# A change to a kernel

A Trainium2 kernel in raw Bass. Each change is traced through the code before it is run; then its result is given, and at the end why.

## The inputs

From the reference program:

~~~python
kernel_name = 'mk_xattn_seq_d1_seqx_r4_1e6724'
~~~

The reference program's inputs, by name, type and shape:

~~~text
x: float32 [4, 1024, 256]
ctx_1024: float32 [4, 77, 256]
mask_BxSxS2_ik1: int32 [4, 1024, 77]
L0_xattn_W_Q: float32 [256, 256]
L0_xattn_W_K: float32 [256, 256]
L0_xattn_W_V: float32 [256, 256]
L0_xattn_W_O: float32 [256, 256]
L0_xattn_gamma: float32 [256]
L0_xattn_beta: float32 [256]
~~~

## The kernel

This version passes the check below. Parts that the changes do not touch are left out, as marked.

~~~python
from contextlib import ExitStack
import concourse.bass as bass
from concourse import mybir
F32 = mybir.dt.float32
F16 = mybir.dt.float16
I32 = mybir.dt.int32
ALU = mybir.AluOpType
ACT = mybir.ActivationFunctionType
AX = mybir.AxisListType
P = 128
BATCH = 4
SEQ = 1024
D = 256
HEADS = 16
DK = D // HEADS
KEYS = 77
EPS = 1e-5
BLOCK = 512
BLOCKS = BATCH * SEQ // BLOCK
PER_BATCH = BLOCKS // BATCH
TILES = BLOCK // P
HALVES = D // P
PER_HALF = HEADS // HALVES
PAIRS = HEADS // 2
STEPS = PAIRS
QUADS = HEADS // 4
CHUNKS = BLOCK // 32
Q_ROW = KEYS
# ... lines 29 to 31 left out
KSCALE = 1.0 / float(DK) ** 0.5
GROUPS = [(0, 6), (6, 12), (12, 16)]
UNITS = len(GROUPS) * TILES
# ... lines 35 to 43 stand in the diff
WARM_UP = 40
Y_RING = 4
R_RING = 3
# ... lines 47 to 65 stand in the diff
    with stack:
        def sb(name, shape, dt=F32):
            return stack.enter_context(nc.sbuf_tensor(name, shape, dt))
        def ps(name, shape, dt=F32):
            return stack.enter_context(nc.psum_tensor(name, shape, dt))
        def sem(name):
            return stack.enter_context(nc.semaphore(name))
        x_t = [sb(f"x_t{i}", [P, HALVES, BLOCK]) for i in range(X_RING)]
        mask_i = [sb(f"mask_i{i}", [KEYS, BLOCK], I32) for i in range(2)]
        wq_t, wk_t, wv_t, wo_t = (sb(f"w{c}_t", [P, HALVES, D]) for c in "qkvo")
        ctx_t = sb("ctx_t", [P, HALVES, BATCH * KEYS])
        gamma_sb = sb("gamma_sb", [P, D])
        beta_sb = sb("beta_sb", [P, D])
        ident16 = sb("ident16", [P, P], F16)
        ones16 = sb("ones16", [KEYS, P], F16)
        zeros16 = sb("zeros16", [P, P], F16)
        minus_half = sb("minus_half", [P, TILES])
        all_keys = sb("all_keys", [P, 1])
        k16 = sb("k16", [P, 2, HALVES, BATCH * KEYS], F16)
        kb_flat = sb("kb", [ROWS, HEADS * BATCH * KEYS], F16)
        kb_rows = kb_flat[:, :].rearrange("p (h c) -> p h c", h=HEADS)
        kb = kb_flat[:, :].rearrange("p (h b k) -> p h b k", h=HEADS, b=BATCH)
        v_all = sb("v_all", [KEYS, BATCH, HEADS, 32])
        eq16 = [sb(f"eq16_{i}", [KEYS, BLOCK], F16) for i in range(2)]
        not_full = [sb(f"not_full{i}", [P, BLOCK], F16) for i in range(2)]
        mask_t = [sb(f"mask_t{i}", [KEYS, BLOCK], F16) for i in range(2)]
        q32 = sb("q32", [P, HALVES, BLOCK])
        q16 = sb("q16", [P, HALVES, 2, BLOCK], F16)
        R = [sb(f"R{i}", [ROWS, HEADS, BLOCK], F16) for i in range(R_RING)]
        neg_max = sb("neg_max", [P, TILES, HEADS], F16)
        neg_max_t = sb("neg_max_t", [HEADS, BLOCK], F16)
        first_max_all = sb("first_max", [P, len(GROUPS), TILES, HEADS], F16)
        first_max = [first_max_all[:, g, :, :] for g in range(len(GROUPS))]
        first_max_t = [sb(f"first_max_t{g}", [HEADS, BLOCK], F16) for g in range(len(GROUPS))]
        probs = sb("probs", [KEYS, PAIRS, 2, BLOCK])
# ... lines 101 to 103 left out
        ctx_e = [sb(f"ctx_e{i}", [P, HALVES, BLOCK]) for i in range(2)]
        y = [sb(f"y{i}", [P, TILES, D]) for i in range(Y_RING)]
        bn = sb("bn", [P, TILES, 6])
        mean_var = sb("mean_var", [P, TILES, 2])
        var_eps = sb("var_eps", [P, TILES])
        neg_mean = sb("neg_mean", [P, TILES])
        rstd = sb("rstd", [P, TILES])
        shift = sb("shift", [P, TILES])
        bn_last = sb("bn_last", [P, TILES, 6])
        mean_var_last = sb("mean_var_last", [P, TILES, 2])
        var_eps_last = sb("var_eps_last", [P, TILES])
        rstd_last = sb("rstd_last", [P, TILES])
        warm_sb = sb("warm_sb", [P, 2])
        scores_ps = [ps(f"scores_ps{i}", [P, 2, BLOCK]) for i in range(2)]
        max_ps = [ps(f"max_ps{i}", [P, BLOCK]) for i in range(2)]
# ... lines 119 to 128 stand in the diff
        s_x = [sem(f"s_x{i}") for i in range(Y_RING)]
        s_y = [sem(f"s_y{i}") for i in range(Y_RING)]
# ... lines 131 to 137 stand in the diff
        s_R = [[sem(f"s_R{i}_{e}") for e in range(HALVES)] for i in range(R_RING)]
        max_done, max_reduced = sem("max_done"), sem("max_reduced")
        first_mask, warm = sem("first_mask"), sem("warm")
        first_zero, first_done, first_ready = sem("first_zero"), sem("first_done"), sem("first_ready")
        s_first = [sem(f"s_first{g}") for g in range(len(GROUPS))]
        nm_done, nm_ready, s_nm = sem("nm_done"), sem("nm_ready"), sem("s_nm")
        scores_done, exp_done = sem("scores_done"), sem("exp_done")
        pv_done, pv_turned = sem("pv_done"), sem("pv_turned")
        rden_ready, ctx_normed, ctx_e_ready = sem("rden_ready"), sem("ctx_normed"), sem("ctx_e_ready")
        out_done, out_ready = sem("out_done"), sem("out_ready")
        bn_ready, mv_ready = sem("bn_ready"), sem("mv_ready")
        ve_ready, rstd_ready, shift_ready = sem("ve_ready"), sem("rstd_ready"), sem("shift_ready")
        y_normed, y_gamma, y_beta = sem("y_normed"), sem("y_gamma"), sem("y_beta")
        last_added, last_scaled, last_shifted = sem("last_added"), sem("last_scaled"), sem("last_shifted")
        last_bn, last_mv, last_ve, last_rstd = sem("last_bn"), sem("last_mv"), sem("last_ve"), sem("last_rstd")
        PARTS = 3
        def q_rows(of, part, lo, hi):
            return of[Q_ROW + part:MAX_ROW:PARTS, lo:hi, :]
        x_rows = x.rearrange("b (m p t) d -> p (b m) t d", p=P, t=TILES)
        out_rows = out.rearrange("b (m p t) d -> p (b m) t d", p=P, t=TILES)
        block = stack.enter_context(nc.Block())
        N = BLOCKS
        @block.sync
        def _(sp):
            def load_xt(m):
                if m >= X_RING:
                    sp.wait_ge(q_done, HALVES * (m - X_RING + 1))
                sp.dma_start(x_t[m % X_RING][:, :, :], x_cols[m, :, :].rearrange("p (t q) -> p t q", t=HALVES)
                             ).then_inc(s_xt[m % X_RING], 16)
            def load_mask_i(m):
                if m >= 2:
                    sp.wait_ge(eq_ready, m - 1)
                sp.dma_start(mask_i[m % 2][:, :], mask_cols[m, :, :]).then_inc(s_mask[m % 2], 16)
            def load_x(m):
                if m >= Y_RING:
                    sp.wait_ge(s_y[m % Y_RING], 16 * (m // Y_RING))
                sp.dma_start(y[m % Y_RING][:, :, :], x_rows[:, m, :, :]).then_inc(s_x[m % Y_RING], 16)
            def free_R(m, e):
                if m >= R_RING:
                    sp.wait_ge(scores_done, PAIRS * (m - R_RING) + (e + 1) * PAIRS // HALVES)
            def load_mask(m, e):
                lo, hi = e * PER_HALF, (e + 1) * PER_HALF
                sp.wait_ge(mask_ready, m + 1)
                free_R(m, e)
                sp.dma_start(R[m % R_RING][0:KEYS, lo:hi, :],
                             mask_t[m % 2][:, :].unsqueeze(1).to_broadcast([KEYS, PER_HALF, BLOCK])
                             ).then_inc(s_R[m % R_RING][e], 16)
            def load_q(m, e):
                lo, hi = e * PER_HALF, (e + 1) * PER_HALF
                free_R(m, e)
                sp.wait_ge(q_high, HALVES * m + e + 1)
                for part in (0, 2):
# ... lines 190 to 202 stand in the diff
            load_mask_i(0)
            sp.dma_start(wk_t[:, :, :], w_k).then_inc(s_wk, 16)
            load_xt(0)
            load_mask_i(1)
            load_xt(1)
# ... lines 208 to 227 stand in the diff
            for n in range(N):
                if 1 <= n and n + 2 < N:
                    load_mask(n + 2, 1)
                    load_q(n + 2, 1)
                if n + 4 < N:
# ... lines 233 to 235 left out
                if n + 3 < N:
# ... lines 237 to 240 left out
            store_y(N - 3)
            store_y(N - 2)
            for half in range(2):
                sp.wait_ge(last_shifted, half + 1)
                sp.dma_start(out_rows[:, N - 1, 2 * half:2 * half + 2, :], y[(N - 1) % Y_RING][:, 2 * half:2 * half + 2, :]
                             ).then_inc(s_y[(N - 1) % Y_RING], 16)
            for i in range(Y_RING):
                uses = (N - 1 - i) // Y_RING + 1
                sp.wait_ge(s_y[i], 16 * (uses + (i == (N - 1) % Y_RING)))
        @block.gpsimd
        def _(pool):
            def eq(m):
                pool.wait_ge(s_mask[m % 2], 16 * (m // 2 + 1))
                pool.wait_ge(count_done, m - 1)
                pool.wait_ge(mask_ready, m - 1)
                nc.gpsimd.tensor_scalar(eq16[m % 2][:, :], mask_i[m % 2][:, :], 1.0, BIG, ALU.is_equal, ALU.mult
# ... lines 257 to 263 stand in the diff
                                        ).then_inc(mask_ready, 1)
            def q_lo(m, e):
                pool.wait_ge(q_high, HALVES * m + e + 1)
                nc.gpsimd.tensor_tensor(q16[:, e, 1, :], q32[:, e, :], q16[:, e, 0, :], ALU.subtract).then_inc(q_low, 1)
            def norm(m, t):
                v, u = t // 2, t % 2
                pool.wait_ge(rden_ready, QUADS * m + t + 1)
                if m > 0:
                    pool.wait_ge(ctx_e_ready, HALVES * (m - 1) + v + 1)
                nc.gpsimd.tensor_tensor(ctx_n[:, v, :, u * DK:(u + 1) * DK], ctx_q[:, t % 2, :, 0:DK],
                                        rden[:, t % 2, :].unsqueeze(2).to_broadcast([P, CHUNKS, DK]),
                                        ALU.mult).then_inc(ctx_normed, 1)
            def moments(m):
                pool.wait_ge(mv_ready, TILES * (m + 1))
# ... lines 278 to 280 left out
                nc.gpsimd.tensor_scalar(neg_mean[:, :], mean_var[:, :, 0], -1.0, None, ALU.mult).then_inc(ve_ready, 1)
# ... lines 282 to 284 left out
                nc.gpsimd.tensor_tensor(shift[:, :], rstd[:, :], neg_mean[:, :], ALU.mult).then_inc(shift_ready, 1)
            def times_gamma(m, half):
                rows = y[m % Y_RING][:, 2 * half:2 * half + 2, :]
# ... lines 288 to 290 left out
                nc.gpsimd.tensor_tensor(rows, rows, gamma_sb[:, :].unsqueeze(1).to_broadcast([P, 2, D]),
                                        ALU.mult).then_inc(y_gamma, 1)
            def plus_beta(m, half):
                rows = y[m % Y_RING][:, 2 * half:2 * half + 2, :]
                pool.wait_ge(y_gamma, 2 * m + half + 1)
                nc.gpsimd.tensor_tensor(rows, rows, beta_sb[:, :].unsqueeze(1).to_broadcast([P, 2, D]),
                                        ALU.add).then_inc(y_beta, 1)
            pool.memset(ones16[:, :], 1.0).then_inc(consts, 1)
            pool.memset(all_keys[:, :], KEYS * BIG).then_inc(consts, 1)
            pool.memset(zeros16[:, :], 0.0).then_inc(consts, 1)
            pool.wait_ge(consts, 3)
            pool.affine_select(out=ident16[:, :], in_=zeros16[:, :], compare_op=ALU.not_equal, fill=1.0,
# ... lines 303 to 306 left out
            pool.memset(v_all[:, :, :, DK:DK + 1], 1.0).then_inc(v_zero, 1)
            pool.wait_ge(v_zero, 2)
            pool.memset(first_max_all[:, :, :, :], 0.0).then_inc(first_zero, 1)
# ... lines 310 to 322 stand in the diff
                    mask_product(n + 3)
                if n >= 3:
                    plus_beta(n - 3, 0)
                if n + 3 < N:
                    q_lo(n + 3, 0)
                norm(n, 0)
                if n >= 3:
                    plus_beta(n - 3, 1)
                if n + 3 < N:
                    q_lo(n + 3, 1)
                if n >= 2:
                    moments(n - 2)
                norm(n, 1)
                if n + 4 < N:
                    eq(n + 4)
                norm(n, 2)
                if n >= 2:
                    times_gamma(n - 2, 0)
            times_gamma(N - 3, 1)
            norm(N - 1, 3)
            moments(N - 2)
            for half in range(2):
                plus_beta(N - 3, half)
            for half in range(2):
                times_gamma(N - 2, half)
            for half in range(2):
                two = slice(2 * half, 2 * half + 2)
                pool.wait_ge(last_ve, half + 1)
                nc.gpsimd.tensor_tensor(rstd_last[:, two], var_eps_last[:, two], minus_half[:, two], ALU.pow).then_inc(last_rstd, 1)
# ... lines 352 to 363 stand in the diff
                if m > 0:
                    act.wait_ge(s_R[(m - 1) % R_RING][e], loaded_R(m - 1))
# ... lines 366 to 372 stand in the diff
                nc.scalar.activation(v_all[:, 2 * i:2 * i + 2, :, 0:DK],
                                     (pv_ps, work_ps)[i][0:KEYS, :].rearrange("k (b h d) -> k b h d", b=2, d=DK),
                                     ACT.Copy).then_inc(v_ready, 1)
# ... lines 376 to 382 stand in the diff
                act.wait_ge(nm_done, m)
                if m > 1:
                    act.wait_ge(s_nm, 16 * (m - 1))
                nc.scalar.activation(neg_max_t[:, :], max16[0:HEADS, 0:BLOCK], ACT.Copy).then_inc(nm_ready, 1)
# ... lines 387 to 390 left out
            def exp(n, s):
# ... lines 392 to 394 left out
                nc.scalar.activation(probs[:, s, :, :], scores_ps[s % 2][0:KEYS, :, :], ACT.Exp).then_inc(exp_done, 1)
            def apply(m, t):
                if t == 0:
                    act.wait_ge(shift_ready, m + 1)
                done = nc.scalar.activation(y[m % Y_RING][:, t, :], y[m % Y_RING][:, t, :], ACT.Identity,
                                            bias=shift[:, t:t + 1], scale=rstd[:, t:t + 1])
                if t % 2 == 1:
                    done.then_inc(y_normed, 1)
            act.dma_start(ctx_t[:, :, :], ctx_cols).then_inc(s_ctx, 16)
            act.dma_start(wq_t[:, :, :], w_q).then_inc(s_wq, 16)
# ... lines 405 to 438 stand in the diff
                            apply(n - 2, t)
            for t in range(TILES):
                apply(N - 2, t)
        @block.vector
# ... lines 443 to 463 stand in the diff
                if m > 0:
                    dve.wait_ge(q_low, HALVES * (m - 1) + e + 1)
                nc.vector.tensor_tensor(q32[:, e, :], bank, not_full[m % 2][:, :], ALU.mult).then_inc(q_scaled, 1)
            def reduce_max(m, u):
                g, t = u // TILES, u % TILES
                lo, hi = GROUPS[g]
                dve.wait_ge(max_done, UNITS * m + u + 1)
                if m == 0 and u == 0:
                    dve.wait_ge(first_zero, 1)
                if u == 0 and m > 1:
                    dve.wait_ge(nm_done, m - 1)
                to = neg_max if m > 0 else first_max[g]
                nc.vector.tensor_reduce(to[:, t, lo:hi],
                                        max_ps[u % 2][:, 0:(hi - lo) * KEYS].rearrange("p (h k) -> p h k", k=KEYS),
                                        AX.X, ALU.max, negate=True).then_inc(max_reduced, 1)
            def turn(m, t):
# ... lines 480 to 482 left out
                nc.vector.transpose(ctx_q[:, t % 2, :, :], pv_ps[:, :]).then_inc(pv_turned, 1)
# ... lines 484 to 490 left out
            def residual(m, half):
                rows = y[m % Y_RING][:, 2 * half:2 * half + 2, :]
                dve.wait_ge(out_done, 2 * m + half + 1)
                dve.wait_ge(s_x[m % Y_RING], 16 * (m // Y_RING + 1))
                nc.vector.tensor_tensor(rows, work_ps[:, :].rearrange("p (t d) -> p t d", d=D), rows, ALU.add
                                        ).then_inc(out_ready, 1)
            def stats(m, half):
                dve.wait_ge(out_ready, 2 * m + half + 1)
                for t in (2 * half, 2 * half + 1):
                    nc.vector.bn_stats(bn[:, t, :], y[m % Y_RING][:, t, :]).then_inc(bn_ready, 1)
                if half == 0 and m > 0:
                    dve.wait_ge(ve_ready, 2 * m)
# ... lines 503 to 511 stand in the diff
                nc.vector.tensor_copy(R[0][0:KEYS, e * PER_HALF:(e + 1) * PER_HALF, :],
                                      mask_t[0][:, :].unsqueeze(1).to_broadcast([KEYS, PER_HALF, BLOCK])).then_inc(first_mask, 1)
# ... lines 514 to 549 stand in the diff
                    if s in (4, 6) and last:
                        residual(n - 1, s // 2 - 2)
                    for m, u in before:
                        reduce_max(m, u)
# ... lines 554 to 561 left out
                    if s in (5, 6) and last:
# ... lines 563 to 565 left out
                    for m, u in behind:
                        reduce_max(m, u)
            turn(N - 1, 3)
            turn_back(N - 1, 1)
            m, rows = N - 1, y[(N - 1) % Y_RING]
            dve.wait_ge(s_x[m % Y_RING], 16 * (m // Y_RING + 1))
            for half in range(2):
                two = slice(2 * half, 2 * half + 2)
                for t in (2 * half, 2 * half + 1):
                    dve.wait_ge(out_done, 2 * m + t + 1)
                    nc.vector.tensor_tensor(rows[:, t, :], last_ps[t], rows[:, t, :], ALU.add).then_inc(last_added, 1)
                for t in (2 * half, 2 * half + 1):
                    dve.wait_ge(last_added, t + 1)
                    nc.vector.bn_stats(bn_last[:, t, :], rows[:, t, :]).then_inc(last_bn, 1)
# ... lines 580 to 584 left out
            for t in range(TILES):
                nc.vector.scalar_tensor_tensor(out=rows[:, t, :], in0=rows[:, t, :], scalar=mean_var_last[:, t, 0:1],
                                               in1=gamma_sb[:, :], op0=ALU.subtract, op1=ALU.mult).then_inc(last_scaled, 1)
            for half in range(2):
                dve.wait_ge(last_rstd, half + 1)
                for t in (2 * half, 2 * half + 1):
                    dve.wait_ge(last_scaled, t + 1)
                    done = nc.vector.scalar_tensor_tensor(out=rows[:, t, :], in0=rows[:, t, :], scalar=rstd_last[:, t:t + 1],
                                                          in1=beta_sb[:, :], op0=ALU.mult, op1=ALU.add)
# ... lines 594 to 614 stand in the diff
                    last = nc.tensor.matmul(bank, wq_t[:, t, e * P:(e + 1) * P], x_t[m % X_RING][:, t, :],
                                            start=(t == 0), stop=(t == HALVES - 1))
                last.then_inc(q_done, 1)
            def max_unit(m, u):
                g, t = u // TILES, u % TILES
                lo, hi = GROUPS[g]
                if t == 0:
                    if m == 0:
# ... lines 623 to 628 stand in the diff
                    pe.wait_ge(nm_ready, m - 1)
                for h in range(lo, hi):
                    last = nc.tensor.matmul(max_ps[u % 2][:, (h - lo) * KEYS:(h - lo + 1) * KEYS],
                                            R[m % R_RING][0:MAX_ROW, h, t * P:(t + 1) * P], kb[0:MAX_ROW, h, m // PER_BATCH, :],
                                            start=True, stop=True)
                last.then_inc(max_done, 1)
# ... lines 635 to 641 stand in the diff
                for t in range(TILES):
                    last = nc.tensor.transpose(max16[0:HEADS, t * P:(t + 1) * P], neg_max[:, t, :], ident16[:, :])
                last.then_inc(nm_done, 1)
            def scores(n, s):
# ... lines 646 to 649 left out
                elif s == 0:
# ... lines 651 to 653 left out
                for i in range(2):
                    last = nc.tensor.matmul(scores_ps[s % 2][0:KEYS, i, :], kb[:, 2 * s + i, n // PER_BATCH, :],
                                            R[n % R_RING][:, 2 * s + i, :], start=True, stop=True)
                last.then_inc(scores_done, 1)
            def values(n, t):
# ... lines 659 to 661 left out
                for j in range(4):
                    last = nc.tensor.matmul(pv_ps[32 * j:32 * (j + 1), :], v_all[:, n // PER_BATCH, 4 * t + j, :],
                                            probs[:, 2 * t + j // 2, j % 2, :], start=True, stop=True)
                last.then_inc(pv_done, 1)
            def project_out(n, half):
                if half == 0:
                    pe.wait_ge(ctx_e_ready, HALVES * (n + 1))
                for i in range(2):
                    q0 = (2 * half + i) * P
                    for v in range(HALVES):
                        last = nc.tensor.matmul(work_ps[:, i * D:(i + 1) * D], ctx_e[n % 2][:, v, q0:q0 + P], wo_t[:, v, :],
                                                start=(v == 0), stop=(v == HALVES - 1))
                last.then_inc(out_done, 1)
            pe.wait_ge(consts, 3)
# ... lines 676 to 743 stand in the diff
                        if s == 3:
                            pe.wait_ge(q_scaled, HALVES * (n + 3) + 1)
# ... lines 746 to 751 stand in the diff
                                pe.wait_ge(out_ready, 2 * (n - 1))
                            project_out(n - 1, 0)
                        if s == 7:
                            pe.wait_ge(out_ready, 2 * (n - 1) + 1)
                            project_out(n - 1, 1)
                    if last_block and s in (3, 5):
# ... lines 758 to 764 stand in the diff
            n = N - 1
            values(n, 3)
            pe.wait_ge(exp_done, PAIRS * N)
            for v in range(HALVES):
                pe.wait_ge(ctx_e_ready, HALVES * n + v + 1)
                for t in range(TILES):
                    last = nc.tensor.matmul(last_ps[t], ctx_e[n % 2][:, v, t * P:(t + 1) * P], wo_t[:, v, :],
                                            start=(v == 0), stop=(v == HALVES - 1))
                    if v == 1:
                        last.then_inc(out_done, 1)
def kernel(**inputs):
# ... lines 776 to 784 left out
    by_d = np.arange(D).reshape(HALVES, PER_HALF, DK).transpose(0, 2, 1).reshape(-1)
    stacked = np.arange(D).reshape(HALVES, 2, 4, DK).transpose(0, 2, 1, 3).reshape(-1)
    laid = {
        "x": x,
        "x_cols": x.reshape(BLOCKS, P, TILES, HALVES, P).transpose(0, 4, 3, 2, 1).reshape(BLOCKS, P, HALVES * BLOCK),
# ... lines 790 to 807 left out
~~~

## The check

Each version is built for the chip and then run in the instruction-level simulator with its race detector on. The run must end, and the outputs must be finite and agree with the reference within bounds. A version can fail by a data race, a semaphore race, a deadlock, NaN or inf, wrong values, a read of memory that it has not written, or a refusal by the build. The simulator fills memory that was never written with NaN and refuses most reads of bytes that still belong to an earlier tile. The race detector takes semaphore waits and drains, with what follows from them, as order. Queue order serves between TensorE's matmuls and transposes, except in the row-tile case below; on another engine it does not order a compute instruction's write after an earlier compute instruction's read, whatever the distance. It also counts as data races, when nothing orders them, two engines on one PSUM bank and 32-partition quadrant, reads included; two matmuls from different row tiles of one tiling mode into one bank and quadrant; and two Pool instructions in which different Q7 cores both read or both write the same 16 partitions, the cores being counted from each operand's start partition. A wait on an engine's compute instruction covers its earlier compute instructions. Most reads of SBUF or PSUM bytes last written under another tensor's name are refused, padding included.

## Change 1, to the kernel above

~~~diff
--- before.py
+++ after.py
@@ -35,9 +35,14 @@
 HALVES_OF_GROUP = [(0,), (0, 1), (1,)]
 UNITS_EARLY = [0, 0, 0, 0, 0, 2, 2, 2]
 UNITS_LATE = [1, 2, 2, 1, 0, 0, 0, 0]
-UNITS_FIRST = [3, 3, 3, 3, 0, 0, 0, 0]
 EARLY = sum(UNITS_EARLY)
 NM_AT = 4
+OWN_FIRST = [2, 2, 0, 0, 0, 0, 0, 0]
+NEXT_FIRST = [0, 0, 3, 3, 3, 3, 0, 0]
+EARLY_FIRST = [0, 0, 0, 0, 0, 0, 2, 2]
+UNITS_SECOND = [2, 2, 2, 2, 0, 0, 0, 0]
+NM_FIRST = 5
+PAIR_KEYS = 2 * KEYS
 LOADS_R = 4
 FIRST_LOADS_R = 3
 X_RING = 2
@@ -47,19 +52,24 @@
 def loaded_R(m):
     loads = LOADS_R * (m // R_RING + 1)
     return 16 * (loads - LOADS_R + FIRST_LOADS_R if m % R_RING == 0 else loads)
+def nm_at(n):
+    return NM_FIRST if n == 0 else NM_AT
 def units_of_step(n, s):
-    if s <= NM_AT:
-        each, first = (UNITS_FIRST, 0) if n == 0 else (UNITS_LATE, EARLY)
-        m = n + 1
+    if n == 0:
+        rows = [(0, UNITS - sum(OWN_FIRST), OWN_FIRST), (1, 0, NEXT_FIRST), (2, 0, EARLY_FIRST)]
+    elif n == 1:
+        rows = [(2, sum(EARLY_FIRST), UNITS_SECOND), (3, 0, UNITS_EARLY)]
     else:
-        each, first, m = UNITS_EARLY, 0, n + 2
-    if m >= BLOCKS:
-        return []
-    u = first + sum(each[:s])
-    return [(m, u + i) for i in range(each[s])]
+        rows = [(n + 1, EARLY, UNITS_LATE), (n + 2, 0, UNITS_EARLY)]
+    return [(m, first + sum(each[:s]) + i) for m, first, each in rows if m < BLOCKS for i in range(each[s])]
 def split_units(n, s):
     units = units_of_step(n, s)
-    before = 0 if s == NM_AT + 1 else max(len(units) - 1, 1)
+    if s == nm_at(n) + 1:
+        before = 0
+    elif s == nm_at(n):
+        before = len(units)
+    else:
+        before = max(len(units) - 1, 1)
     return units[:before], units[before:]
 def cross_attention(nc, x, x_cols, ctx_cols, mask_cols, w_q, w_k, w_v, w_o, gamma, beta, out):
     stack = ExitStack()
@@ -119,10 +129,11 @@
         pv_ps = ps("pv_ps", [P, BLOCK])
         work_ps = ps("work_ps", [P, BLOCK])
         max16 = max_ps[0][:, :].bitcast(F16)
-        pv16, work16 = pv_ps[:, :].bitcast(F16), work_ps[:, :].bitcast(F16)
-        first_max_ps = [pv16, work16, work16]
-        count_ps = [work_ps, work_ps, pv_ps]
-        q_ps = [[scores_ps[m][:, e, :] for e in range(HALVES)] for m in (0, 1, 0)]
+        pv16 = pv_ps[:, :].bitcast(F16)
+        k_ps = [max_ps[0][:, 0:PAIR_KEYS], max_ps[1][:, 0:PAIR_KEYS],
+                work_ps[:, 0:PAIR_KEYS], work_ps[:, PAIR_KEYS:2 * PAIR_KEYS]]
+        k_second = work_ps[:, 0:2 * PAIR_KEYS].rearrange("p (e c) -> p e c", e=HALVES)
+        q_ps = [[scores_ps[m][:, e, :] for e in range(HALVES)] for m in (0, 1)]
         last_ps = [max_ps[0][:, 0:D], max_ps[1][:, 0:D], scores_ps[0][:, 0, 0:D], scores_ps[0][:, 1, 0:D]]
         s_wq, s_wk, s_wv, s_wo, s_ctx, s_gb = (sem(f"s_{c}") for c in ("wq", "wk", "wv", "wo", "ctx", "gb"))
         s_xt = [sem(f"s_xt{i}") for i in range(X_RING)]
@@ -131,7 +142,7 @@
         s_mask = [sem(f"s_mask{i}") for i in range(2)]
         consts, tail_ones, tail_mask = sem("consts"), sem("tail_ones"), sem("tail_mask")
         k_done, k_high, k_low = sem("k_done"), sem("k_high"), sem("k_low")
-        s_kb = [sem(f"s_kb{e}") for e in range(HALVES)]
+        s_kb = [[sem(f"s_kb{p}_{e}") for e in range(HALVES)] for p in range(2)]
         v_zero, v_done, v_ready = sem("v_zero"), sem("v_done"), sem("v_ready")
         eq_ready, count_done, nf_ready, mask_ready = sem("eq_ready"), sem("count_done"), sem("nf_ready"), sem("mask_ready")
         q_done, q_scaled, q_high, q_low = sem("q_done"), sem("q_scaled"), sem("q_high"), sem("q_low")
@@ -190,13 +201,14 @@
                     sp.dma_start(q_rows(R[m % R_RING], part, lo, hi), q16[:, e, 0, :]).then_inc(s_R[m % R_RING][e], 16)
                 sp.wait_ge(q_low, HALVES * m + e + 1)
                 sp.dma_start(q_rows(R[m % R_RING], 1, lo, hi), q16[:, e, 1, :]).then_inc(s_R[m % R_RING][e], 16)
-            def load_k(e):
+            def load_k(p, e):
                 lo, hi = e * PER_HALF, (e + 1) * PER_HALF
-                sp.wait_ge(k_high, e + 1)
+                pair = slice(p * PAIR_KEYS, (p + 1) * PAIR_KEYS)
+                sp.wait_ge(k_high, HALVES * p + e + 1)
                 for part in (0, 1):
-                    sp.dma_start(q_rows(kb_rows, part, lo, hi), k16[:, 0, e, :]).then_inc(s_kb[e], 16)
-                sp.wait_ge(k_low, e + 1)
-                sp.dma_start(q_rows(kb_rows, 2, lo, hi), k16[:, 1, e, :]).then_inc(s_kb[e], 16)
+                    sp.dma_start(q_rows(kb_rows, part, lo, hi)[:, :, pair], k16[:, 0, e, pair]).then_inc(s_kb[p][e], 16)
+                sp.wait_ge(k_low, HALVES * p + e + 1)
+                sp.dma_start(q_rows(kb_rows, 2, lo, hi)[:, :, pair], k16[:, 1, e, pair]).then_inc(s_kb[p][e], 16)
             def store_y(m):
                 sp.wait_ge(y_beta, 2 * (m + 1))
                 sp.dma_start(out_rows[:, m, :, :], y[m % Y_RING][:, :, :]).then_inc(s_y[m % Y_RING], 16)
@@ -208,20 +220,23 @@
             sp.wait_ge(consts, 1)
             sp.dma_start(kb_flat[MAX_ROW:ROWS, :].rearrange("p (n k) -> p n k", k=KEYS),
                          ones16[0:1, 0:KEYS].unsqueeze(1).to_broadcast([1, HEADS * BATCH, KEYS])).then_inc(tail_ones, 16)
-            load_k(0)
+            load_k(0, 0)
+            load_k(0, 1)
             load_q(0, 0)
-            load_k(1)
             load_q(0, 1)
             load_mask_i(2)
             load_mask(1, 0)
             load_mask(1, 1)
             load_xt(2)
             load_q(1, 0)
+            load_k(1, 0)
+            load_k(1, 1)
             load_q(1, 1)
             load_mask_i(3)
             load_xt(3)
             for e in range(HALVES):
                 load_mask(2, e)
+            for e in range(HALVES):
                 load_q(2, e)
             for w, to in ((gamma, gamma_sb), (beta, beta_sb)):
                 sp.dma_start(to[:, :], w.rearrange("(a d) -> a d", a=1).to_broadcast([P, D])).then_inc(s_gb, 16)
@@ -257,7 +272,9 @@
                                         ).then_inc(eq_ready, 1)
             def mask_product(m):
                 pool.wait_ge(nf_ready, m + 1)
-                if m > 2:
+                if m == 2:
+                    pool.wait_ge(first_mask, HALVES)
+                else:
                     for e in range(HALVES):
                         pool.wait_ge(s_R[(m - 2) % R_RING][e], loaded_R(m - 2))
                 nc.gpsimd.tensor_tensor(mask_t[m % 2][:, :], eq16[m % 2][:, :], not_full[m % 2][0:KEYS, :], ALU.mult
@@ -310,13 +327,22 @@
             pool.wait_ge(first_zero, 1)
             pool.memset(minus_half[:, :], -0.5).then_inc(consts, 1)
             pool.wait_ge(consts, 5)
-            for m in range(3):
-                for e in range(HALVES):
-                    q_lo(m, e)
+            q_lo(1, 0)
+            eq(2)
+            q_lo(1, 1)
+            mask_product(2)
             eq(3)
-            for n in range(N):
-                if n >= 1:
-                    norm(n - 1, 3)
+            q_lo(2, 0)
+            norm(0, 0)
+            q_lo(2, 1)
+            norm(0, 1)
+            mask_product(3)
+            q_lo(3, 0)
+            norm(0, 2)
+            eq(4)
+            q_lo(3, 1)
+            for n in range(1, N):
+                norm(n - 1, 3)
                 if n >= 3:
                     times_gamma(n - 3, 1)
                 if n + 3 < N:
@@ -352,12 +378,12 @@
                 plus_beta(N - 2, half)
         @block.scalar
         def _(act):
-            def nf(m, bank):
+            def nf(m):
                 act.wait_ge(count_done, m + 1)
                 if m >= 2:
                     act.wait_ge(q_scaled, HALVES * (m - 1))
                     act.wait_ge(mask_ready, m - 1)
-                nc.scalar.activation(not_full[m % 2][:, :], bank[:, :], ACT.Sign, bias=all_keys[:, :], scale=-1.0
+                nc.scalar.activation(not_full[m % 2][:, :], work_ps[:, :], ACT.Sign, bias=all_keys[:, :], scale=-1.0
                                      ).then_inc(nf_ready, 1)
             def q_hi(m, e):
                 act.wait_ge(q_scaled, HALVES * m + e + 1)
@@ -366,7 +392,11 @@
                 nc.scalar.activation(q16[:, e, 0, :], q32[:, e, :], ACT.Copy).then_inc(q_high, 1)
             def k_hi(e):
                 act.wait_ge(k_done, e + 1)
-                nc.scalar.activation(k16[:, 0, e, :], max_ps[e][:, 0:BATCH * KEYS], ACT.Copy, scale=KSCALE).then_inc(k_high, 1)
+                nc.scalar.activation(k16[:, 0, e, 0:PAIR_KEYS], k_ps[e], ACT.Copy, scale=KSCALE).then_inc(k_high, 1)
+            def k_hi_second():
+                act.wait_ge(k_done, 2 * HALVES)
+                nc.scalar.activation(k16[:, 0, :, PAIR_KEYS:2 * PAIR_KEYS], k_second, ACT.Copy, scale=KSCALE
+                                     ).then_inc(k_high, HALVES)
             def v_copy(i):
                 act.wait_ge(v_done, i + 1)
                 act.wait_ge(v_zero, 2)
@@ -376,7 +406,7 @@
             def turn_first_max(g):
                 lo, hi = GROUPS[g]
                 act.wait_ge(first_done, g + 1)
-                nc.scalar.activation(first_max_t[g][:, :], first_max_ps[g][0:HEADS, 0:BLOCK], ACT.Copy).then_inc(first_ready, 1)
+                nc.scalar.activation(first_max_t[g][:, :], pv16[0:HEADS, 0:BLOCK], ACT.Copy).then_inc(first_ready, 1)
                 act.wait_ge(first_ready, g + 1)
                 act.dma_start(R[0][MAX_ROW:ROWS, lo:hi, :], first_max_t[g][lo:hi, :]).then_inc(s_first[g], 16)
             def turn_max(m):
@@ -405,34 +435,41 @@
             act.wait_ge(consts, 2)
             nc.scalar.activation(warm_sb[:, 0:1], all_keys[:, :], ACT.Sign)
             act.dma_start(wv_t[:, :, :], w_v).then_inc(s_wv, 16)
-            nf(0, count_ps[0])
+            nf(0)
             k_hi(0)
+            k_hi(1)
             q_hi(0, 0)
-            k_hi(1)
             act.dma_start(wo_t[:, :, :], w_o).then_inc(s_wo, 16)
             q_hi(0, 1)
-            nf(1, count_ps[1])
+            nf(1)
             v_copy(0)
             q_hi(1, 0)
+            k_hi_second()
             turn_first_max(0)
+            v_copy(1)
             q_hi(1, 1)
-            v_copy(1)
+            nf(2)
             turn_first_max(1)
-            nf(2, count_ps[2])
-            q_hi(2, 0)
-            turn_first_max(2)
-            q_hi(2, 1)
             for n in range(N):
                 for s in range(STEPS):
                     exp(n, s)
-                    if n + 3 < N:
+                    if n == 0:
+                        if s == 1:
+                            turn_first_max(2)
+                        if s in (2, 4, 6):
+                            q_hi(2 + s // 6, s // 2 - 1 if s < 6 else 0)
+                        if s == 4:
+                            nf(3)
+                    elif n + 3 < N:
                         if s == 0:
-                            nf(n + 3, work_ps)
+                            if n == 1:
+                                q_hi(3, 1)
+                            nf(n + 3)
                         if s == 2:
                             q_hi(n + 3, 0)
                         if s == 4:
                             q_hi(n + 3, 1)
-                    if s == NM_AT and n + 1 < N:
+                    if s == nm_at(n) and n + 1 < N:
                         turn_max(n + 1)
                     if s in (6, 7) and n >= 2:
                         for t in (2 * (s - 6), 2 * (s - 6) + 1):
@@ -443,21 +480,24 @@
         def _(dve):
             def eq(m):
                 dve.wait_ge(s_mask[m % 2], 16 * (m // 2 + 1))
-                if m >= 2:
-                    dve.wait_ge(count_done, m - 1)
-                    dve.wait_ge(mask_ready, m - 1)
                 nc.vector.tensor_scalar(eq16[m % 2][:, :], mask_i[m % 2][:, :], 1.0, BIG, ALU.is_equal, ALU.mult
                                         ).then_inc(eq_ready, 1)
             def mask_product(m):
                 dve.wait_ge(nf_ready, m + 1)
-                if m >= 2:
-                    dve.wait_ge(first_mask, HALVES)
                 nc.vector.tensor_tensor(mask_t[m % 2][:, :], eq16[m % 2][:, :], not_full[m % 2][0:KEYS, :], ALU.mult
                                         ).then_inc(mask_ready, 1)
             def k_lo(e):
                 dve.wait_ge(k_high, e + 1)
-                nc.vector.scalar_tensor_tensor(out=k16[:, 1, e, :], in0=max_ps[e][:, 0:BATCH * KEYS], scalar=KSCALE,
-                                               in1=k16[:, 0, e, :], op0=ALU.mult, op1=ALU.subtract).then_inc(k_low, 1)
+                nc.vector.scalar_tensor_tensor(out=k16[:, 1, e, 0:PAIR_KEYS], in0=k_ps[e], scalar=KSCALE,
+                                               in1=k16[:, 0, e, 0:PAIR_KEYS], op0=ALU.mult, op1=ALU.subtract).then_inc(k_low, 1)
+            def k_lo_second():
+                pair = slice(PAIR_KEYS, 2 * PAIR_KEYS)
+                dve.wait_ge(k_high, 2 * HALVES)
+                nc.vector.scalar_tensor_tensor(out=k16[:, 1, :, pair], in0=k_second, scalar=KSCALE,
+                                               in1=k16[:, 0, :, pair], op0=ALU.mult, op1=ALU.subtract).then_inc(k_low, HALVES)
+            def q_lo(m, e):
+                dve.wait_ge(q_high, HALVES * m + e + 1)
+                nc.vector.tensor_tensor(q16[:, e, 1, :], q32[:, e, :], q16[:, e, 0, :], ALU.subtract).then_inc(q_low, 1)
             def q_scale(m, e, bank):
                 dve.wait_ge(q_done, HALVES * m + e + 1)
                 dve.wait_ge(nf_ready, m + 1)
@@ -503,9 +543,9 @@
                 for t in (2 * half, 2 * half + 1):
                     dve.wait_ge(bn_ready, TILES * m + t + 1)
                     nc.vector.bn_aggr(mean_var[:, t, :], bn[:, t, :]).then_inc(mv_ready, 1)
-            def copy_tail(lo, hi):
-                nc.vector.tensor_scalar(kb[0:KEYS, lo:hi, :, :].rearrange("p h b k -> p (h b) k"),
-                                        ident16[0:KEYS, 0:KEYS].unsqueeze(1).to_broadcast([KEYS, (hi - lo) * BATCH, KEYS]),
+            def copy_tail(p, lo, hi):
+                nc.vector.tensor_scalar(kb[0:KEYS, lo:hi, 2 * p:2 * p + 2, :],
+                                        ident16[0:KEYS, 0:KEYS].unsqueeze(1).unsqueeze(1).to_broadcast([KEYS, hi - lo, 2, KEYS]),
                                         -BIG, None, ALU.mult).then_inc(tail_mask, 1)
             def spread_mask(e):
                 dve.wait_ge(mask_ready, 1)
@@ -514,36 +554,44 @@
             nc.vector.memset(warm_sb[:, 1:2], 0.0)
             eq(0)
             dve.wait_ge(consts, 4)
-            copy_tail(0, 8)
+            copy_tail(0, 0, 8)
+            copy_tail(0, 8, 16)
             mask_product(0)
             k_lo(0)
+            k_lo(1)
             spread_mask(0)
+            spread_mask(1)
             q_scale(0, 0, q_ps[0][0])
-            k_lo(1)
             eq(1)
+            q_lo(0, 0)
             q_scale(0, 1, q_ps[0][1])
-            spread_mask(1)
-            copy_tail(8, 16)
+            q_lo(0, 1)
             mask_product(1)
-            for u in range(UNITS):
+            copy_tail(1, 0, 8)
+            q_scale(1, 0, q_ps[1][0])
+            k_lo_second()
+            for u in range(TILES):
                 reduce_max(0, u)
-                if u == 1:
-                    q_scale(1, 0, q_ps[1][0])
-                if u == 3:
-                    q_scale(1, 1, q_ps[1][1])
-                if u == 7:
-                    eq(2)
-                if u == 9:
-                    mask_product(2)
-            for e in range(HALVES):
-                q_scale(2, e, q_ps[2][e])
+            reduce_max(0, TILES)
+            reduce_max(0, TILES + 1)
+            q_scale(1, 1, q_ps[1][1])
+            reduce_max(0, TILES + 2)
+            reduce_max(0, TILES + 3)
             for n in range(N):
                 last = n == N - 1
                 for s in range(STEPS):
                     before, behind = split_units(n, s)
+                    if n == 0 and s in (2, 4):
+                        q_scale(2, s // 2 - 1, work_ps[:, :])
+                    if n == 0 and s == 6:
+                        q_scale(3, 0, work_ps[:, :])
+                    if n == 0 and s == 7:
+                        copy_tail(1, 8, 16)
+                    if n == 1 and s == 0:
+                        q_scale(3, 1, work_ps[:, :])
                     if s == 0 and n >= 2:
                         residual(n - 2, 1)
-                    if s in (2, 4) and n + 3 < N:
+                    if s in (2, 4) and 1 <= n and n + 3 < N:
                         q_scale(n + 3, s // 2 - 1, work_ps[:, :])
                     if s == 6 and n >= 1 and not last:
                         residual(n - 1, 0)
@@ -594,21 +642,22 @@
                 done.then_inc(last_shifted, 1)
         @block.tensor
         def _(pe):
-            def count(m, bank):
+            def count(m):
                 pe.wait_ge(eq_ready, m + 1)
-                nc.tensor.matmul(bank[:, :], ones16[:, :], eq16[m % 2][:, :], start=True, stop=True).then_inc(count_done, 1)
-            def project_k(e):
+                nc.tensor.matmul(work_ps[:, :], ones16[:, :], eq16[m % 2][:, :], start=True, stop=True).then_inc(count_done, 1)
+            def project_k(p, e):
                 for t in range(HALVES):
-                    last = nc.tensor.matmul(max_ps[e][:, 0:BATCH * KEYS], wk_t[:, t, e * P:(e + 1) * P], ctx_t[:, t, :],
+                    last = nc.tensor.matmul(k_ps[HALVES * p + e], wk_t[:, t, e * P:(e + 1) * P],
+                                            ctx_t[:, t, p * PAIR_KEYS:(p + 1) * PAIR_KEYS],
                                             start=(t == 0), stop=(t == HALVES - 1))
                 last.then_inc(k_done, 1)
-            def project_v(i):
-                for b in (2 * i, 2 * i + 1):
-                    for t in range(HALVES):
-                        last = nc.tensor.matmul((pv_ps, work_ps)[i][0:KEYS, (b % 2) * D:(b % 2 + 1) * D],
-                                                ctx_t[:, t, b * KEYS:(b + 1) * KEYS], wv_t[:, t, :],
-                                                start=(t == 0), stop=(t == HALVES - 1))
-                last.then_inc(v_done, 1)
+            def project_v(i, b):
+                for t in range(HALVES):
+                    last = nc.tensor.matmul((pv_ps, work_ps)[i][0:KEYS, b * D:(b + 1) * D],
+                                            ctx_t[:, t, (2 * i + b) * KEYS:(2 * i + b + 1) * KEYS], wv_t[:, t, :],
+                                            start=(t == 0), stop=(t == HALVES - 1))
+                if b == 1:
+                    last.then_inc(v_done, 1)
             def project_q(m, e, bank):
                 pe.wait_ge(s_xt[m % X_RING], 16 * (m // X_RING + 1))
                 for t in range(HALVES):
@@ -623,6 +672,10 @@
                         pe.wait_ge(first_mask, max(HALVES_OF_GROUP[g]) + 1)
                     for e in HALVES_OF_GROUP[g]:
                         pe.wait_ge(s_R[m % R_RING][e], loaded_R(m))
+                        if m == 0 or m == N // 2:
+                            pe.wait_ge(s_kb[m // (N // 2)][e], 48)
+                    if m == N // 2:
+                        pe.wait_ge(tail_mask, 4)
                 if UNITS * m + u >= 2:
                     pe.wait_ge(max_reduced, UNITS * m + u - 1)
                 if u == 0 and m > 1:
@@ -635,7 +688,7 @@
             def turn_first_max(g):
                 pe.wait_ge(max_reduced, TILES * (g + 1))
                 for t in range(TILES):
-                    last = nc.tensor.transpose(first_max_ps[g][0:HEADS, t * P:(t + 1) * P], first_max[g][:, t, :], ident16[:, :])
+                    last = nc.tensor.transpose(pv16[0:HEADS, t * P:(t + 1) * P], first_max[g][:, t, :], ident16[:, :])
                 last.then_inc(first_done, 1)
             def turn_max(m):
                 pe.wait_ge(max_reduced, UNITS * (m + 1))
@@ -676,68 +729,86 @@
             for _ in range(WARM_UP):
                 nc.tensor.matmul(q_ps[1][1][:, 0:P], zeros16[:, :], zeros16[:, :], start=True, stop=True)
             pe.wait_ge(consts, 4)
-            count(0, count_ps[0])
+            count(0)
             pe.wait_ge(s_wk, 16)
             pe.wait_ge(s_ctx, 16)
-            project_k(0)
+            project_k(0, 0)
+            project_k(0, 1)
             pe.wait_ge(s_wq, 16)
             project_q(0, 0, q_ps[0][0])
-            project_k(1)
             project_q(0, 1, q_ps[0][1])
             pe.wait_ge(nf_ready, 1)
-            count(1, count_ps[1])
+            count(1)
             pe.wait_ge(s_wv, 16)
-            project_v(0)
-            pe.wait_ge(s_kb[0], 48)
-            pe.wait_ge(tail_mask, 1)
+            project_v(0, 0)
+            project_v(0, 1)
+            project_q(1, 0, q_ps[1][0])
+            pe.wait_ge(nf_ready, 2)
+            project_k(1, 0)
+            project_k(1, 1)
+            pe.wait_ge(tail_mask, 2)
             pe.wait_ge(k_low, HALVES)
-            for u in range(UNITS):
-                if u == TILES:
-                    pe.wait_ge(s_kb[1], 48)
-                    pe.wait_ge(tail_mask, 2)
-                max_unit(0, u)
-                if u == 1:
-                    project_q(1, 0, q_ps[1][0])
-                if u == 3:
-                    pe.wait_ge(v_ready, 1)
-                    turn_first_max(0)
-                    project_q(1, 1, q_ps[1][1])
-                if u == 5:
-                    pe.wait_ge(nf_ready, 2)
-                    project_v(1)
-                if u == 7:
-                    pe.wait_ge(v_ready, 2)
-                    turn_first_max(1)
-                if u == 9:
-                    pe.wait_ge(first_ready, 1)
-                    count(2, count_ps[2])
-                    pe.wait_ge(q_scaled, HALVES)
-                    project_q(2, 0, q_ps[2][0])
-            pe.wait_ge(first_ready, 2)
-            turn_first_max(2)
-            project_q(2, 1, q_ps[2][1])
-            pe.wait_ge(q_scaled, 3 * HALVES)
-            pe.wait_ge(first_ready, 3)
-            pe.wait_ge(s_wo, 16)
+            max_unit(0, 0)
+            max_unit(0, 1)
+            pe.wait_ge(k_high, 2 * HALVES)
+            pe.wait_ge(k_low, 2 * HALVES)
+            project_v(1, 0)
+            max_unit(0, 2)
+            max_unit(0, 3)
+            project_v(1, 1)
+            pe.wait_ge(v_ready, 1)
+            turn_first_max(0)
+            max_unit(0, 4)
+            max_unit(0, 5)
+            project_q(1, 1, q_ps[1][1])
+            max_unit(0, 6)
+            max_unit(0, 7)
+            pe.wait_ge(v_ready, 2)
+            count(2)
+            pe.wait_ge(first_ready, 1)
+            turn_first_max(1)
+            pe.wait_ge(q_scaled, HALVES)
             pe.wait_ge(tail_ones, 16)
             for n in range(N):
                 last_block = n == N - 1
                 for s in range(STEPS):
                     before, behind = split_units(n, s)
+                    if n == 0 and s == 1:
+                        pe.wait_ge(q_scaled, 2 * HALVES)
                     scores(n, s)
                     for m, u in before:
                         max_unit(m, u)
+                    if n == 0:
+                        if s == 1:
+                            pe.wait_ge(nf_ready, 3)
+                            project_q(2, 0, work_ps[:, :])
+                        if s == 2:
+                            pe.wait_ge(first_ready, 2)
+                            turn_first_max(2)
+                            pe.wait_ge(first_ready, 3)
+                        if s == 3:
+                            pe.wait_ge(q_scaled, 2 * HALVES + 1)
+                            project_q(2, 1, work_ps[:, :])
+                        if s == 5:
+                            pe.wait_ge(nf_ready, 4)
+                            project_q(3, 0, work_ps[:, :])
+                        if s == 7:
+                            pe.wait_ge(q_scaled, 3 * HALVES + 1)
+                            project_q(3, 1, work_ps[:, :])
                     if s == 0 and n >= 1:
                         values(n - 1, 3)
                     if s in (2, 4, 6):
                         values(n, s // 2 - 1)
-                    if n + 3 < N:
+                    if n == 0 and s == 4:
+                        pe.wait_ge(q_scaled, 3 * HALVES)
+                        count(3)
+                    if 1 <= n and n + 3 < N:
                         if s == 0:
                             if n >= 2:
                                 pe.wait_ge(out_ready, 2 * (n - 1))
                             else:
-                                pe.wait_ge(nf_ready, n + 3)
-                            count(n + 3, work_ps)
+                                pe.wait_ge(q_scaled, 4 * HALVES)
+                            count(n + 3)
                         if s == 1:
                             pe.wait_ge(nf_ready, n + 4)
                             project_q(n + 3, 0, work_ps[:, :])
@@ -746,6 +817,8 @@
                             project_q(n + 3, 1, work_ps[:, :])
                     if n >= 1 and not last_block:
                         if s == 5:
+                            if n == 1:
+                                pe.wait_ge(s_wo, 16)
                             if n + 3 < N:
                                 pe.wait_ge(q_scaled, HALVES * (n + 4))
                             else:
@@ -758,7 +831,7 @@
                         half = (s - 3) // 2
                         pe.wait_ge(out_ready, 2 * (n - 1) + half)
                         project_out(n - 1, half)
-                    if s == NM_AT and n + 1 < N:
+                    if s == nm_at(n) and n + 1 < N:
                         turn_max(n + 1)
                     for m, u in behind:
                         max_unit(m, u)
~~~

### Trace

1. Hunks in order.
- Constants: `UNITS_FIRST` goes; `OWN_FIRST`, `NEXT_FIRST`, `EARLY_FIRST`, `UNITS_SECOND`, `NM_FIRST = 5`, `PAIR_KEYS = 154` come.
- `units_of_step`, `split_units`, `nm_at`: block 0 keeps four of its max units for steps 0 and 1.
- PSUM views: `k_ps`, `k_second` in `max_ps` and `work_ps`; all counts go to `work_ps`, all first-max turns to `pv16`.
- `s_kb` becomes 2 × 2.
- SP: `load_k(p, e)` per batch pair; new order.
- Pool: takes `eq(2)`, `mask_product(2)`; trip 0 unrolled; `q_lo(0, e)` leaves.
- ACT: `k_hi_second`; `turn_first_max(2)` after `exp(0, 1)`; `q_hi`, `nf(3)` moved.
- DVE: `k_lo_second`, `q_lo`, `copy_tail(p, lo, hi)`; new order.
- PE: `project_k(p, e)`, `project_v(i, b)`, new waits in `max_unit`, new prologue, new `n == 0` steps; `turn_first_max(2)` at `s == 2`.

2. Unit schedule. N = 8, UNITS = 12, STEPS = 8, EARLY = 6. For n = 0 the rows give: s0 (0,8),(0,9); s1 (0,10),(0,11); s2 (1,0..2); s3 (1,3..5); s4 (1,6..8); s5 (1,9..11); s6 (2,0),(2,1); s7 (2,2),(2,3). For n = 1: (2,4..11) over s0..s3, then (3,0..5) over s5..s7. For n = 2: (3,6..11), (4,0..5). The prologue issues (0,0..7) on PE and DVE. The units run in rising order with no gap, so `max_done` and `max_reduced` counts hold. With two units `before` is 1; at n = 0, s5 all three precede `turn_max(1)`, which needs `max_reduced` 24. Consistent.

3. K in PSUM. `k_ps[2]`, `k_ps[3]` are columns 0:154 and 154:308 of the one `work_ps` bank. The Trainium skill, "PSUM — Partial Sum Buffer", states that a group's first matmul clears the written-bits of the bank but not the data. `project_k(1, 0)` finishes its two matmuls before `project_k(1, 1)` starts, so the groups do not interleave. PE waits `nf_ready` 2 before overwriting count 1. ACT reads after `k_done` 4, DVE after `k_high` 4, and `project_v(1, 0)` waits `k_low` 4. `max_unit(0, 0)` reuses `max_ps[0]` behind `k_low` 2. `project_v(1, 0)` and `(1, 1)` have only `max_ps` matmuls between them. No fault here.

4. `kb` loads. Each `s_kb[p][e]` gets three DMAs, 48. `max_unit` waits `s_kb[m // 4][e]` at m = 0 and m = 4; batches 2 and 3 start at block 4, which matches pair 1. `tail_mask` 2 covers both pair-0 copies; `tail_mask` 4 arrives at DVE n = 0, s7, ahead of (4,0) at n = 2, s5.

5. The third first-max turn on PE and ACT. Could the two queues wait on each other?
PE order for n = 0: s0 `scores(0,0)`, (0,8), (0,9); s1 `scores(0,1)`, (0,10), `project_q(2,0)`, (0,11); s2 `scores(0,2)`, (1,0), then `pe.wait_ge(first_ready, 2)`, `turn_first_max(2)`, which raises `first_done` to 3.
ACT order: `exp(0,0)`, `exp(0,1)`, then `if s == 1: turn_first_max(2)` with `act.wait_ge(first_done, g + 1)`, that is 3, then `exp(0,2)`.
ACT therefore stands after `exp(0,1)` until PE is through `scores(0,2)`, (1,0) and the turn. `scores(0,2)` reuses `scores_ps[0]`, which needs `exp(0,0)` only, and that is done. Its heads are 4 and 5, group 0 of `GROUPS`, whose max row came with `s_first[0]` in the prologue. Heads 12 and up begin at s = 6. The waits of `scores` (lines 646 to 653) and `exp` (392 to 394) are left out. By data need no cycle arises at `scores(0,2)`.

6. `max_unit(1, 0)` at s2 waits `s_R[1][0]` at `loaded_R(1)` = 64: `load_mask(1,0)` and three DMAs of `load_q(1,0)`. These need `mask_ready` 2 (DVE prologue), `q_high` 3 (ACT prologue), `q_low` 3 (first Pool `q_lo(1, 0)`). It waits `max_reduced` 11. DVE order: s0 reduces (0,8),(0,9), s1 (0,10),(0,11), with `turn` lines left out. `turn_first_max(2)` on PE needs `max_reduced` 12, met at DVE s1. The chain completes.

7. After the turn PE waits `first_ready` 3, so ACT's read of `pv16` ends before `values(0, 0)` writes `pv_ps`. `values(0,0)` needs `exp(0,1)`, done. Earlier turns: turn 0 waits `v_ready` 1, turn 1 `first_ready` 1, turn 2 `first_ready` 2. The `pv_ps` bank is ordered throughout.

8. `work_ps` through block 0. `count(2)` waits `v_ready` 2; `project_q(2,0)` `nf_ready` 3; `project_q(2,1)` `q_scaled` 5; `count(3)` `q_scaled` 6; `project_q(3,0)` `nf_ready` 4; `project_q(3,1)` `q_scaled` 7; `count(4)` `q_scaled` 8; each names the last reader. `q_scale(2,0)` waits `q_low` 3 and `q_done` 5, both available. `q_scale(2,1)` at DVE s4 waits `q_done` 6 from PE s3. At PE s4 `count(3)` precedes the behind unit (1,8); DVE s4 runs `q_scale(2,1)` first. Fine.

9. ACT at n = 0: s2 `q_hi(2,0)`, s4 `q_hi(2,1)` and `nf(3)`, s5 `turn_max(1)`, s6 `q_hi(3,0)`; n = 1, s0 `q_hi(3,1)`, `nf(4)`. `q_hi(2,0)` waits `s_R[1][0]` 64. `q_hi(2,1)` waits `s_R[1][1]` 64. `q_hi(3,0)` waits `s_R[2][0]` 64, which needs `load_q(2,0)` on SP, behind `load_xt(3)` (`q_done` 4), `load_mask(2,e)` (`mask_ready` 3) and `q_low` 5. `nf(3)` waits `q_scaled` 4, `mask_ready` 2, `count_done` 4; `count(3)` needs `eq_ready` 4, from Pool `eq(3)`, which waits `count_done` 2, `mask_ready` 2 and `load_mask_i(3)` (`eq_ready` 2). All met.

10. Pool order. `q_lo(2,0)` needs `q_high` 5 (ACT s2). `norm(0,0)` needs `values(0,0)` turned on DVE. `q_lo(2,1)` needs ACT s4. `norm(0,1)` follows `values(0,1)` at PE s4. `mask_product(3)` needs `nf_ready` 4 and `s_R[1]` loaded. `q_lo(3,0)` needs ACT s6, which needs `q_scale(3,0)` at the head of DVE s6. `norm(0,2)` follows `values(0,2)` at PE s6; turn 2 reuses `ctx_q[:, 0]`, freed by `norm(0,0)`. Unit (2,0) at PE s6 needs `s_R[2][0]`, available after `q_low` 5. `split_units` puts both s6 units behind, after `turn_max(1)` has been copied. `max_unit(2,0)` waits `nm_ready` 1. No cycle.

11. Shared buffers with a moved writer. `mask_product(2)` overwrites `mask_t[0]` after `first_mask` 2, and reads `eq16[0]` written by Pool `eq(2)`; order comes through `nf_ready` 3, `count_done` 3, `eq_ready` 3. `eq_ready` is raised by DVE `eq(0)`, `eq(1)`, then Pool `eq(2)`, which waits `s_mask[0]` 32, `count_done` 1, `mask_ready` 1; it comes after `q_lo(1,0)`, behind `q_high` 3, `q_scaled` 3, so after DVE `eq(1)`. `mask_ready` 3 from Pool follows `q_lo(1,1)`, after DVE `mask_product(1)`. Is Pool's `q_low` 3 after DVE's `q_lo(0,1)`? `q_scale(1,0)` stands after it on DVE, and a wait on it covers earlier ones. `q_scale(1,0)` overwrites `q32[:, 0]` behind `q_low` 1. `q_hi(1,e)` waits `s_R[0][e]` 48.

12. Scores banks. `scores(0,0)` waits `q_scaled` 2, `scores(0,1)` `q_scaled` 4. At PE s0, half 1 of `scores_ps[1]` is a different bank. `reduce_max(2,0)` waits `nm_done` 1. `copy_tail` has three free dimensions, [heads, 2, 77], which fits the four-dimension operand layout of the Trainium skill, "SBUF — State Buffer". `s_wo` is waited before the first `project_out`.

13. Weighing. No printed line gives a race, cycle or unwritten read. The riskiest new access is ACT's late `turn_first_max(2)` read of `pv16` just ahead of `values(0, 0)`, closed by `pe.wait_ge(first_ready, 3)`. The waits in `scores` and `turn` are not printed. The forecast is a pass.

Verdict before the run: it passes the check (chance of passing: 66 in 100).

### Result

The version passed the check. It also gave the right result on a Trainium2 chip.

## Why change 1 passed

A near version failed with a data race:

~~~text
PsumBankConflict: PSUM bank conflict (core 0): Activation READ(work_ps) and the earlier PE WRITE(work_ps) both use PSUM bank 7, partitions 0-31, and nothing orders them: the earlier instruction is PE instruction #60 and engine Activation is only synchronized with PE instructions through #58.
Prior Instruction I-1692 :  PE Matmult out=[dt.float32@work_ps_set+154:[[512, 128], [1, 154]]] in=[dt.float32@ctx_t_set+462:[[616, 128], [1, 154]], dt.float32@wk_t_set+384:[[512, 128], [1, 128]]] start_tensor_calc=False stop_tensor_calc=True tile_size=(128, 128) tile_position=(0, 0)  update:S[k_done]++1
[cut]
~~~

From that version to this one (the hunks that bear on the fault; 2 others are left out):

~~~diff
--- before.py
+++ after.py
@@ -133,4 +133,5 @@
         k_ps = [max_ps[0][:, 0:PAIR_KEYS], max_ps[1][:, 0:PAIR_KEYS],
                 work_ps[:, 0:PAIR_KEYS], work_ps[:, PAIR_KEYS:2 * PAIR_KEYS]]
+        k_second = work_ps[:, 0:2 * PAIR_KEYS].rearrange("p (e c) -> p e c", e=HALVES)
         q_ps = [[scores_ps[m][:, e, :] for e in range(HALVES)] for m in (0, 1)]
         last_ps = [max_ps[0][:, 0:D], max_ps[1][:, 0:D], scores_ps[0][:, 0, 0:D], scores_ps[0][:, 1, 0:D]]
@@ -390,8 +391,11 @@
                     act.wait_ge(s_R[(m - 1) % R_RING][e], loaded_R(m - 1))
                 nc.scalar.activation(q16[:, e, 0, :], q32[:, e, :], ACT.Copy).then_inc(q_high, 1)
-            def k_hi(p, e):
-                act.wait_ge(k_done, HALVES * p + e + 1)
-                nc.scalar.activation(k16[:, 0, e, p * PAIR_KEYS:(p + 1) * PAIR_KEYS], k_ps[HALVES * p + e], ACT.Copy,
-                                     scale=KSCALE).then_inc(k_high, 1)
+            def k_hi(e):
+                act.wait_ge(k_done, e + 1)
+                nc.scalar.activation(k16[:, 0, e, 0:PAIR_KEYS], k_ps[e], ACT.Copy, scale=KSCALE).then_inc(k_high, 1)
+            def k_hi_second():
+                act.wait_ge(k_done, 2 * HALVES)
+                nc.scalar.activation(k16[:, 0, :, PAIR_KEYS:2 * PAIR_KEYS], k_second, ACT.Copy, scale=KSCALE
+                                     ).then_inc(k_high, HALVES)
             def v_copy(i):
                 act.wait_ge(v_done, i + 1)
@@ -441,6 +445,5 @@
             v_copy(0)
             q_hi(1, 0)
-            k_hi(1, 0)
-            k_hi(1, 1)
+            k_hi_second()
             turn_first_max(0)
             v_copy(1)
@@ -484,9 +487,13 @@
                 nc.vector.tensor_tensor(mask_t[m % 2][:, :], eq16[m % 2][:, :], not_full[m % 2][0:KEYS, :], ALU.mult
                                         ).then_inc(mask_ready, 1)
-            def k_lo(p, e):
-                pair = slice(p * PAIR_KEYS, (p + 1) * PAIR_KEYS)
-                dve.wait_ge(k_high, HALVES * p + e + 1)
-                nc.vector.scalar_tensor_tensor(out=k16[:, 1, e, pair], in0=k_ps[HALVES * p + e], scalar=KSCALE,
-                                               in1=k16[:, 0, e, pair], op0=ALU.mult, op1=ALU.subtract).then_inc(k_low, 1)
+            def k_lo(e):
+                dve.wait_ge(k_high, e + 1)
+                nc.vector.scalar_tensor_tensor(out=k16[:, 1, e, 0:PAIR_KEYS], in0=k_ps[e], scalar=KSCALE,
+                                               in1=k16[:, 0, e, 0:PAIR_KEYS], op0=ALU.mult, op1=ALU.subtract).then_inc(k_low, 1)
+            def k_lo_second():
+                pair = slice(PAIR_KEYS, 2 * PAIR_KEYS)
+                dve.wait_ge(k_high, 2 * HALVES)
+                nc.vector.scalar_tensor_tensor(out=k16[:, 1, :, pair], in0=k_second, scalar=KSCALE,
+                                               in1=k16[:, 0, :, pair], op0=ALU.mult, op1=ALU.subtract).then_inc(k_low, HALVES)
             def q_lo(m, e):
                 dve.wait_ge(q_high, HALVES * m + e + 1)
@@ -563,6 +570,5 @@
             copy_tail(1, 0, 8)
             q_scale(1, 0, q_ps[1][0])
-            k_lo(1, 0)
-            k_lo(1, 1)
+            k_lo_second()
             for u in range(TILES):
                 reduce_max(0, u)
~~~

The delicate place is the second K pair. `k_ps[2]` and `k_ps[3]` are columns 0:154 and 154:308 of `work_ps`, which is one bank. The rule comes from the check and from the Trainium skill, "PSUM — Partial Sum Buffer": two engines must not use one bank and quadrant at once, even at disjoint columns.

This version reads both halves in one instruction. `k_hi_second` waits `act.wait_ge(k_done, 2 * HALVES)`, that is 4, so both `project_k(1, 0)` and `project_k(1, 1)` have finished. `k_lo_second` waits `k_high` 4, so DVE follows ACT. PE waits `k_high` and `k_low` 4 before `project_v(1, 0)` reuses the bank.

The near version's `k_hi(1, 0)` waited `k_done` 3 only. The message names PE instruction #60, writing `work_ps_set+154` with `stop_tensor_calc=True` and raising `k_done`: the last matmul of `project_k(1, 1)`. ACT was synchronized only through #58, two matmuls earlier, the end of `project_k(1, 0)`. The reader is likely `k_hi(1, 0)`; its instruction is cut from the message. The per-half wait is safe for pair 0, where `k_ps[0]` and `k_ps[1]` lie in separate `max_ps` tensors. The near version's `k_lo(1, 0)` could also have met `k_hi(1, 1)` on that bank (not run). The skill page agrees with the message and reports wrong reads for such collisions.

The trace in hindsight. Step 3 decided it: it placed both halves in the one `work_ps` bank and closed the reads with `k_done` 4, `k_high` 4 and `k_low` 4, though it cited the written-bits rule, not the bank-collision rule. Step 13 ranked the `pv16` read as riskiest; the near run points to the K bank. Two steps misstate the unit split, without effect on the verdict. Step 2's "With two units `before` is 1" fails where `s == nm_at(n) + 1`, for there `before` is 0, as step 10 says for s6 of block 0. Step 5 leaves out unit (1,1): with three units at n = 0, s2 `before` is 2, so (1,0) and (1,1) both precede `turn_first_max(2)`; (1,1) waits `max_reduced` 12, as the turn does. Steps 5, 6, 7 and 10 rested on left-out waits in `scores`, `exp`, `values` and `turn`; the result settles that they form no cycle and leave no race the detector reports.

To carry over. When two matmul results are packed into disjoint columns of one PSUM bank and quadrant, check that the first ACT or DVE read waits for the last matmul into that bank, not only for its own columns, unless that matmul itself waits for the read, and that an ACT and a DVE reader are ordered with each other.
